# Residual graph-network layer with edge MLP, mean aggregation and node MLP

A Trainium2 kernel in raw Bass, and a series of changes to it. Each change is traced through the code, then its result is given.

The kernel normalises node features into `h_sb`, projects them into `p_sb` and stores them as a DRAM `table`. A main loop of 51 steps with eight slots each covers 403 live groups of 512 edges: sync loads edge attributes and a 64-row window of `table`, and the tensor engine runs two MLP layers and sums edges of equal source through the masks in `S`. The scalar engine evacuates PSUM, the vector engine builds one-hots, masks and `idx`, and gpsimd scatter-adds `scat` into four copies of `sums`; a second branch, chosen by `mode`, gathers table rows when a group's destinations leave the window. A final loop over 13 chunks adds the four copies, divides by the count, applies the node MLP and adds `x_sb`. Named semaphores with explicit counts order every hand-off, and ring buffers and PSUM banks are reused only behind such waits.

## The inputs

The reference program's inputs, by name, type and shape:

~~~text
x: float32 [6250, 64]
src: int32 [206250]
dst: int32 [206250]
edge_attr_64: float32 [206250, 64]
L0_gnn_u: float32 [16, 32]
L0_gnn_W1: float32 [128, 128]
L0_gnn_b1: float32 [128]
L0_gnn_W2: float32 [128, 128]
L0_gnn_b2: float32 [128]
L0_gnn_Wa: float32 [128, 224]
L0_gnn_ba: float32 [128]
L0_gnn_Wb: float32 [64, 128]
L0_gnn_bb: float32 [64]
~~~

## The kernel

This version passes the check below.

~~~python
import concourse.bass as bass
from concourse import mybir
from contextlib import ExitStack
N, E, D, H, DU = 6250, 206250, 64, 128, 32
P = 128
TILE = 128
TPG = 4
GE = TILE * TPG
UNROLL = 8
STEPS = -(-E // (GE * UNROLL))
NG = -(-E // GE)
NT = NG * TPG
PAIRS = -(-NG // 2)
WIN = 64
GPP = 4
RB = -(-N // (P * 4)) * 4
NROWS = P * RB
RCH = 4
NCH = RB // RCH
HALVES = [(0, 7), (7, NCH)]
C = H + 1
SCRAP = N
GRING, GLEAD = 4, 3
NACC = 4
OLAG = 8
NSETS = 4
EPS = 1e-5
assert NG <= P * GPP and N + P < NROWS and N + WIN <= NROWS
def build(nc, x, src_cols, dst_cols, src_rows, dst_rows, ea, u, w1t, b1, w2t, b2, wat, ba, wbt, bb, out):
    f32, bf16, i32 = mybir.dt.float32, mybir.dt.bfloat16, mybir.dt.int32
    ALU = mybir.AluOpType
    ACT = mybir.ActivationFunctionType
    AX = mybir.AxisListType
    ds = bass.ds
    table = nc.dram_tensor("p_table", (NROWS, H), f32, kind="Internal").ap()
    sums = nc.dram_tensor("sums", (NSETS * NROWS, C), f32, kind="Internal").ap()
    ctx = ExitStack()
    with ctx:
        def sb(name, shape, dt):
            return ctx.enter_context(nc.sbuf_tensor(name, shape, dt))
        def sem(name):
            return ctx.enter_context(nc.semaphore(name))
        x_sb = sb("x_sb", [P, RB, D], f32)
        h_sb = sb("h_sb", [P, RB, D], f32)
        o_sb = h_sb
        hT = sb("hT", [P, NCH, RCH // 2, P], f32)
        sq = sb("sq", [P, RB, D], f32)
        RW = GPP * GE
        KC = RCH * C
        regA = sb("regA", [P, max(2 * RW, 4 * 2 * GE + 4 * TPG * C + GRING * TPG * H)], f32)
        src_ri = regA[:, 0:RW].bitcast(i32).rearrange("p (b e) -> p b e", e=GE)
        src_rf = regA[:, 0:RW].rearrange("p (b e) -> p b e", e=GE)
        dst_ri = regA[:, RW:2 * RW].bitcast(i32).rearrange("p (b e) -> p b e", e=GE)
        R = regA[:, 0:4 * 2 * GE].rearrange("p (q e) -> p q e", q=UNROLL)
        o1 = 4 * 2 * GE
        scat = regA[:, o1:o1 + 4 * TPG * C].rearrange("p (s t c) -> p s t c", s=4, c=C)
        o2 = o1 + 4 * TPG * C
        X = regA[:, o2:o2 + GRING * TPG * H].rearrange("p (s t f) -> p s t f", s=GRING, f=H)
        regB = sb("regB", [P, max(RB * H, NACC * NSETS * KC)], f32)
        p_sb = regB[:, 0:RB * H].rearrange("p (r f) -> p r f", f=H)
        SA = regB[:, 0:NACC * NSETS * KC].rearrange("p (s k c) -> p s k c", s=NACC, k=NSETS)
        srcH = sb("srcH", [P, GPP, GE], bf16)
        srcL = sb("srcL", [P, GPP, GE], bf16)
        dstR = sb("dstR", [P, GPP, GE], bf16)
        far = sq.rearrange("p r f -> p (r f)")[:, 0:RW // 2].bitcast(bf16)
        srcI = sb("srcI", [P, NT], i32)
        srcF = sb("srcF", [P, NT], f32)
        home = sb("home", [P, NT], f32)
        toscrap = sb("toscrap", [P, NT], f32)
        dstI = sb("dstI", [P, NT], i32)
        base = sb("base", [1, P * GPP], i32)
        L = sb("L", [P, UNROLL, H], f32)
        S = sb("S", [P, 4, TPG, TILE], f32)
        h1 = sb("h1", [P, 2, GE], f32)
        h2 = sb("h2", [P, 2, TPG, C], f32)
        cnt = sb("cnt", [P, UNROLL, TPG], f32)
        extra = sb("extra", [P, 2, TPG], f32)
        idx = sb("idx", [P, UNROLL, TPG], i32)
        gidx = sb("gidx", [P, GRING, TPG], i32)
        zeros = sb("zeros", [P, C * 10], f32)
        ident = sb("ident", [P, P], f32)
        tri = sb("tri", [P, P], f32)
        onesf = sb("onesf", [P, P], f32)
        onesb = sb("onesb", [P, P], bf16)
        sel = sb("sel", [P, P], bf16)
        winrow = sb("winrow", [P, 1], f32)
        oh_row = sb("oh_row", [P, 1], f32)
        scrapc = sb("scrapc", [P, 1], f32)
        epsc = sb("epsc", [P, 1], f32)
        midc = sb("midc", [P, 2], f32)
        tabrow = sb("tabrow", [P, TPG], f32)
        w1x = sb("w1x", [P, 2, H], f32)
        w2 = sb("w2", [H, H], f32)
        wax = sb("wax", [P, 2, H], f32)
        waa = sb("waa", [H, H], f32)
        wau = sb("wau", [DU, H], f32)
        wb = sb("wb", [H, D], f32)
        u0 = sb("u0", [DU, 1], f32)
        b1b = sb("b1b", [P, H], f32)
        b2b = sb("b2b", [P, H], f32)
        b2w = sb("b2w", [P, 2, H], f32)
        b2p = sb("b2p", [P, 3, H], bf16)
        b2R = sb("b2R", [P, TPG, H], bf16)
        bac = sb("bac", [H, 1], f32)
        biasz = sb("biasz", [H, 1], f32)
        bbb = sb("bbb", [P, D], f32)
        stat = sb("stat", [P, 5, RB], f32)
        viol = sb("viol", [P, 6], f32)
        mode = sb("mode", [1, 1], i32)
        rc = sb("rc", [P, 2, RCH], f32)
        def take(width, at=[0]):
            at[0] += width
            return regA[:, at[0] - width:at[0]]
        s2 = take(2 * 2 * KC).rearrange("p (s k) -> p s k", s=2)
        s1 = take(KC)
        agg = take(2 * GE).rearrange("p (s r f) -> p s r f", s=2, f=H)
        aggT = take(2 * GE).rearrange("p (s e) -> p s e", s=2)
        zT = take(2 * GE).rearrange("p (s e) -> p s e", s=2)
        bank = ctx.enter_context(nc.psum_tensor("bank", [P, 8, 512], f32))
        psDst, psSrc = bank[:, 0, :], bank[:, 1, :]
        def psL1(s):
            return bank[:, 2 + s, :]
        def psL2(s):
            return bank[:, 4 + s, :]
        psSum = bank[:, 6:8, 0:2 * C]
        x_in = [sem(f"x_in{n}") for n in range(2)]
        src_rows_in = sem("src_rows_in")
        dst_rows_in = sem("dst_rows_in")
        src_cols_in = sem("src_cols_in")
        dst_cols_in = sem("dst_cols_in")
        base_in = sem("base_in")
        w1_in = sem("w1_in")
        w2_in = sem("w2_in")
        b2_in = sem("b2_in")
        wz_in = sem("wz_in")
        consts = sem("consts")
        zeroed = sem("zeroed")
        sums_zeroed = sem("sums_zeroed")
        dve_step = sem("dve_step")
        act_step = sem("act_step")
        ln_centred = sem("ln_centred")
        ln_squared = sem("ln_squared")
        ln_var = sem("ln_var")
        ln_std = sem("ln_std")
        h_ready = sem("h_ready")
        hT_psum = sem("hT_psum")
        hT_ready = sem("hT_ready")
        p_psum = sem("p_psum")
        p_ready = sem("p_ready")
        table_stored = sem("table_stored")
        far_ready = sem("far_ready")
        viol_sum = sem("viol_sum")
        mode_ready = sem("mode_ready")
        src_high = sem("src_high")
        srcL_ready = sem("srcL_ready")
        dstR_ready = sem("dstR_ready")
        srcF_ready = sem("srcF_ready")
        toscrap_ready = sem("toscrap_ready")
        home_ready = sem("home_ready")
        sel_ready = sem("sel_ready")
        b2_ready = sem("b2_ready")
        xbb_ready = sem("xbb_ready")
        zb_psum = sem("zb_psum")
        biasz_ready = sem("biasz_ready")
        ea_in = [sem(f"ea_in{q}") for q in range(4)]
        win_in = [sem(f"win_in{q}") for q in range(UNROLL)]
        bcast_done = sem("bcast_done")
        oh_ready = sem("oh_ready")
        mask_ready = sem("mask_ready")
        extra_ready = sem("extra_ready")
        idx_ready = sem("idx_ready")
        l1_done = sem("l1_done")
        h1_ready = sem("h1_ready")
        l2_done = sem("l2_done")
        h2_ready = sem("h2_ready")
        sum_done = sem("sum_done")
        scat_ready = sem("scat_ready")
        added = [sem(f"added{k}") for k in range(NSETS)]
        gidx_ready = sem("gidx_ready")
        gathered = [sem(f"gathered{s}") for s in range(GRING)]
        acc_in = [sem(f"acc_in{s}") for s in range(NACC)]
        s2_done = sem("s2_done")
        s1_done = sem("s1_done")
        agg_ready = sem("agg_ready")
        aggT_psum = sem("aggT_psum")
        aggT_ready = sem("aggT_ready")
        z_psum = sem("z_psum")
        z_ready = sem("z_ready")
        o_psum = sem("o_psum")
        o_ready = sem("o_ready")
        stored = sem("stored")
        block = ctx.enter_context(nc.Block())
        def live(i, j):
            return not isinstance(i, int) or 0 <= UNROLL * i + j < NG
        def wait(eng, s, value):
            if not isinstance(value, int) or value > 0:
                eng.wait_ge(s, value)
        def run_steps(eng, step, lead, lag):
            for j in range(-lead, UNROLL):
                step(0, j)
            with eng.Fori(1, STEPS - 1) as i:
                for j in range(UNROLL):
                    step(i, j)
            for j in range(UNROLL + lag):
                step(STEPS - 1, j)
        @block.sync
        def _(sp):
            x_v = x.rearrange("(p r) f -> p r f", p=P)
            for n, (c0, c1) in enumerate(HALVES):
                sp.dma_start(x_sb[:, RCH * c0:RCH * c1, :], x_v[:, RCH * c0:RCH * c1, :]).then_inc(x_in[n], 16)
            sp.dma_start(dst_ri, dst_rows).then_inc(dst_rows_in, 16)
            sp.dma_start(src_ri, src_rows).then_inc(src_rows_in, 16)
            sp.wait_ge(consts, 12)
            for q in range(2):
                sp.dma_start(w1x[q * D:(q + 1) * D, q, :], w1t[0:D, :]).then_inc(w1_in, 16)
            sp.dma_start(b1b[:, :], b1.partition_broadcast(P)).then_inc(w1_in, 16)
            sp.dma_start(L[0:D, :, :], w1t[D:2 * D, :].unsqueeze(1).broadcast_to([D, UNROLL, H])).then_inc(w2_in, 16)
            sp.dma_start(w2[:, :], w2t).then_inc(w2_in, 16)
            with nc.allow_non_contiguous_dma("first dst of each group"):
                sp.dma_start(base[0:1, :], dst_rows[:, :, 0:1].rearrange("(a s) b o -> a (s b o)", a=1)).then_inc(base_in, 16)
            def zero(k):
                sp.dma_start(sums[k * NROWS // 2:(k + 1) * NROWS // 2, :].rearrange("(p a b) c -> p a (b c)", p=P, b=2),
                             zeros[:, 0:2 * C].unsqueeze(1).broadcast_to([P, RB // 4, 2 * C])).then_inc(sums_zeroed, 16)
            def store_p(n):
                c0, c1 = HALVES[n]
                sp.wait_ge(p_ready, c1)
                sp.dma_start(table_v[:, RCH * c0:RCH * c1, :], p_sb[:, RCH * c0:RCH * c1, :]).then_inc(table_stored, 16)
            table_v = table.rearrange("(p r) f -> p r f", p=P)
            sp.wait_ge(zeroed, 1)
            for k in range(4):
                zero(k)
            store_p(0)
            store_p(1)
            sp.wait_ge(srcL_ready, 1)
            sp.wait_ge(dstR_ready, 1)
            sp.wait_ge(base_in, 16)
            sp.wait_ge(w2_in, 32)
            def step(i, j):
                if not live(i, j):
                    return
                g = UNROLL * i + j
                if j % 2 == 0:
                    wait(sp, l1_done, g - UNROLL + 2)
                    sp.dma_start(R[0:D, j:j + 2, :], ea[ds(4 * i + j // 2, 1)].rearrange("o f (q e) -> (o f) q e", q=2)).then_inc(ea_in[j // 2], 16)
                wait(sp, l1_done, g - UNROLL + 1)
                wait(sp, table_stored, 32)
                row = sp.value_load(base[0:1, ds(g, 1)], min_val=0, max_val=N - 1)
                sp.dma_start(L[D:P, j, :], table[ds(row, WIN), :]).then_inc(win_in[j], 16)
                if isinstance(i, int) and i == 0 and j % 2 == 1:
                    zero(4 + j // 2)
            run_steps(sp, step, 0, 0)
            for k in range(NSETS):
                sp.wait_ge(added[k], 16 * -(-(NT - k) // NSETS))
            sums_v = sums.rearrange("(k p r) c -> p k (r c)", k=NSETS, p=P)
            out_v = out.rearrange("(p r) f -> p r f", p=P)
            for c in range(NCH + OLAG):
                if c < NCH:
                    wait(sp, s2_done, c - NACC + 1)
                    sp.dma_start(SA[:, c % NACC, :, :], sums_v[:, :, c * KC:(c + 1) * KC]).then_inc(acc_in[c % NACC], 16)
                if c >= OLAG:
                    n = c - OLAG
                    sp.wait_ge(o_ready, n + 1)
                    sp.dma_start(out_v[:, RCH * n:RCH * (n + 1), :], o_sb[:, RCH * n:RCH * (n + 1), :]).then_inc(stored, 16)
            sp.wait_ge(stored, 16 * NCH)
        @block.gpsimd
        def _(pool):
            nc.gpsimd.memset(ident[:, :], 0.0).then_inc(consts, 1)
            nc.gpsimd.memset(tri[:, :], 1.0).then_inc(consts, 1)
            nc.gpsimd.memset(onesf[:, :], 1.0).then_inc(consts, 1)
            nc.gpsimd.memset(onesb[:, :], 1.0).then_inc(consts, 1)
            nc.gpsimd.memset(h2[:, :, :, H:C], 1.0).then_inc(consts, 1)
            nc.gpsimd.memset(w1x[:, :, :], 0.0).then_inc(consts, 1)
            nc.gpsimd.memset(wax[:, :, :], 0.0).then_inc(consts, 1)
            nc.gpsimd.iota(winrow[:, :], [[0, 1]], base=-D, channel_multiplier=1, allow_small_or_imprecise_dtypes=True).then_inc(consts, 1)
            nc.gpsimd.iota(scrapc[:, :], [[0, 1]], base=SCRAP, channel_multiplier=1, allow_small_or_imprecise_dtypes=True).then_inc(consts, 1)
            nc.gpsimd.iota(tabrow[:, :], [[NROWS, TPG]], base=0, channel_multiplier=0, allow_small_or_imprecise_dtypes=True).then_inc(consts, 1)
            pool.wait_ge(consts, 10)
            nc.gpsimd.affine_select(out=ident[:, :], in_=ident[:, :], compare_op=ALU.not_equal, fill=1.0, base=0,
                                    pattern=[[-1, P]], channel_multiplier=1).then_inc(consts, 1)
            nc.gpsimd.affine_select(out=tri[:, :], in_=tri[:, :], compare_op=ALU.is_ge, fill=0.0, base=0,
                                    pattern=[[-1, P]], channel_multiplier=1).then_inc(consts, 1)
            pool.wait_ge(consts, 12)
            pool.wait_ge(ln_centred, 2)
            pool.wait_ge(wz_in, 16 * 8)
            nc.gpsimd.tensor_tensor(x_sb[:, :, :], x_sb[:, :, :], bbb[:, :].unsqueeze(1).broadcast_to([P, RB, D]), ALU.add).then_inc(xbb_ready, 1)
            pool.wait_ge(src_high, 2)
            nc.gpsimd.tensor_tensor(srcL[:, :, :], src_rf, srcH[:, :, :], ALU.subtract).then_inc(srcL_ready, 1)
            pool.wait_ge(srcF_ready, 1)
            nc.gpsimd.tensor_tensor(home[:, :].rearrange("p (g t) -> p g t", t=TPG), srcF[:, :].rearrange("p (g t) -> p g t", t=TPG),
                                    tabrow[:, :].unsqueeze(1).broadcast_to([P, NG, TPG]), ALU.add).then_inc(home_ready, 1)
            pool.wait_ge(mode_ready, 1)
            pool.wait_ge(table_stored, 32)
            pool.wait_ge(sums_zeroed, 16 * 2 * NSETS)
            nought = pool.alloc_register("nought")
            bound = pool.alloc_register("bound")
            pool.wait_ge(zeroed, 1)
            pool.reg_load(nought, zeros[0:1, 0:1].bitcast(i32))
            def step(i, j, general):
                if general and live(i, j + GLEAD):
                    s = (j + GLEAD) % GRING
                    n = UNROLL * i + j + GLEAD
                    wait(pool, gathered[s], 16 * TPG * (UNROLL // GRING * i + (j + GLEAD) // GRING))
                    wait(pool, l1_done, n - GRING + 1)
                    nc.gpsimd.tensor_copy(gidx[:, s, :], dstI[:, ds(TPG * n, TPG)]).then_inc(gidx_ready, 1)
                    pool.wait_ge(gidx_ready, n + 1)
                    pool.reg_add(bound, nought, NROWS - 1)
                    for t in range(TPG):
                        nc.gpsimd.indirect_dma_start(out=X[:, s, t, :], out_offset=None, in_=table,
                                                     in_offset=bass.IndirectOffsetOnAxis(ap=gidx[:, s, t:t + 1], axis=0), bounds_check=bound).then_inc(gathered[s], 16)
                if not live(i, j) or j < 0:
                    return
                g = UNROLL * i + j
                for t in range(TPG):
                    k = (TPG * j + t) % NSETS
                    wait(pool, added[k], 16 * (UNROLL * TPG // NSETS * i + (TPG * j + t) // NSETS))
                    if t == 0:
                        pool.wait_ge(idx_ready, g + 1)
                        pool.wait_ge(scat_ready, g + 1)
                    pool.reg_add(bound, nought, NSETS * NROWS - 1)
                    nc.gpsimd.indirect_dma_start(out=sums, out_offset=bass.IndirectOffsetOnAxis(ap=idx[:, j, t:t + 1], axis=0),
                                                 in_=scat[:, j % 4, t, :], in_offset=None, bounds_check=bound,
                                                 compute_op=ALU.add).then_inc(added[k], 16)
            general = pool.value_load(mode[0:1, 0:1], min_val=0, max_val=1)
            with pool.If(general == 0):
                run_steps(pool, lambda i, j: step(i, j, False), 0, 0)
            with pool.If(general == 1):
                nc.gpsimd.dma_start(dstI[:, :], dst_cols).then_inc(dst_cols_in, 16)
                pool.wait_ge(dst_cols_in, 16)
                run_steps(pool, lambda i, j: step(i, j, True), GLEAD, 0)
            for c in range(NCH):
                s = c % NACC
                pool.wait_ge(acc_in[s], 16 * (c // NACC + 1))
                wait(pool, s1_done, c - 1)
                nc.gpsimd.tensor_tensor(s2[:, c % 2, :], SA[:, s, 0:2, :].rearrange("p k c -> p (k c)"), SA[:, s, 2:4, :].rearrange("p k c -> p (k c)"), ALU.add).then_inc(s2_done, 1)
        @block.scalar
        def _(act):
            act.dma_start(b2b[:, :], b2.partition_broadcast(P)).then_inc(b2_in, 16)
            act.dma_start(srcI[:, :], src_cols).then_inc(src_cols_in, 16)
            act.wait_ge(consts, 12)
            for q in range(2):
                act.dma_start(wax[q * D:(q + 1) * D, q, :], wat[0:D, :]).then_inc(wz_in, 16)
            act.dma_start(waa[:, :], wat[D:D + H, :]).then_inc(wz_in, 16)
            act.dma_start(wau[:, :], wat[D + H:D + H + DU, :]).then_inc(wz_in, 16)
            act.dma_start(wb[:, :], wbt).then_inc(wz_in, 16)
            with nc.allow_non_contiguous_dma("two columns of a float per partition"):
                act.dma_start(u0[:, :], u[0:1, :].rearrange("a k -> k a")).then_inc(wz_in, 16)
                act.dma_start(bac[:, :], ba.rearrange("(k a) -> k a", a=1)).then_inc(wz_in, 16)
            act.dma_start(bbb[:, :], bb.partition_broadcast(P)).then_inc(wz_in, 16)
            act.wait_ge(ln_centred, 1)
            (a0, a1), (a2, a3) = [(RCH * c0, RCH * c1) for c0, c1 in HALVES]
            nc.scalar.activation(sq[:, a0:a1, :], h_sb[:, a0:a1, :], ACT.Square).then_inc(ln_squared, 1)
            act.wait_ge(ln_centred, 2)
            nc.scalar.activation(sq[:, a2:a3, :], h_sb[:, a2:a3, :], ACT.Square).then_inc(ln_squared, 1)
            act.wait_ge(ln_var, 1)
            nc.scalar.activation(stat[:, 2, a0:a1], stat[:, 1, a0:a1], ACT.Sqrt, bias=epsc[:, :], scale=1.0 / D).then_inc(ln_std, 1)
            act.wait_ge(ln_var, 2)
            nc.scalar.activation(stat[:, 2, a2:a3], stat[:, 1, a2:a3], ACT.Sqrt, bias=epsc[:, :], scale=1.0 / D).then_inc(ln_std, 1)
            act.wait_ge(src_rows_in, 16)
            nc.scalar.activation(srcH[:, :, :], src_ri, ACT.Copy).then_inc(src_high, 1)
            act.wait_ge(src_high, 1)
            nc.scalar.activation(src_rf, src_ri, ACT.Copy).then_inc(src_high, 1)
            for c in range(NCH):
                act.wait_ge(hT_psum, c + 1)
                nc.scalar.activation(hT[:, c, :, :], bank[:, c % 2, 0:RCH // 2 * P].rearrange("p (q e) -> p q e", e=P), ACT.Copy).then_inc(hT_ready, 1)
            act.wait_ge(dstR_ready, 1)
            act.wait_ge(zeroed, 4)
            nc.scalar.activation(far, dstR[:, :, :].rearrange("p b e -> p (b e)"), ACT.Abs, bias=midc[:, 0:1]).then_inc(act_step, 1)
            act.wait_ge(act_step, 1)
            nc.scalar.activation(far, far, ACT.Relu, bias=midc[:, 1:2], accum_out=viol[:, 1:2]).then_inc(far_ready, 1)
            act.wait_ge(far_ready, 1)
            act.wait_ge(src_cols_in, 16)
            nc.scalar.activation(srcF[:, :], srcI[:, :], ACT.Copy).then_inc(srcF_ready, 1)
            act.wait_ge(srcF_ready, 1)
            act.wait_ge(consts, 12)
            nc.scalar.activation(toscrap[:, :], srcF[:, :], ACT.Identity, bias=scrapc[:, :], scale=-1.0).then_inc(toscrap_ready, 1)
            act.wait_ge(zb_psum, 1)
            nc.scalar.activation(biasz[:, :], bank[:, 6, 0:1], ACT.Identity, bias=bac[:, :]).then_inc(biasz_ready, 1)
            def step(i, j):
                if live(i, j):
                    g = UNROLL * i + j
                    act.wait_ge(l1_done, g + 1)
                    wait(act, l2_done, g - 1)
                    nc.scalar.activation(h1[:, j % 2, :], psL1(j % 2), ACT.Relu).then_inc(h1_ready, 1)
                if live(i, j - 1):
                    g = UNROLL * i + j - 1
                    act.wait_ge(l2_done, g + 1)
                    wait(act, sum_done, g - 1)
                    nc.scalar.activation(h2[:, (j - 1) % 2, :, 0:H], psL2((j - 1) % 2).rearrange("p (t f) -> p t f", t=TPG), ACT.Relu).then_inc(h2_ready, 1)
                if live(i, j - 2):
                    g = UNROLL * i + j - 2
                    act.wait_ge(sum_done, g + 1)
                    for t in range(TPG):
                        n = TPG * (j - 2 - 4) + t
                        wait(act, added[n % NSETS], 16 * (UNROLL * TPG // NSETS * i + n // NSETS + 1))
                    nc.scalar.activation(scat[:, (j - 2) % 4, :, :].rearrange("p (a t) c -> p a (t c)", a=2), psSum, ACT.Copy).then_inc(scat_ready, 1)
            run_steps(act, step, 0, 2)
            for c in range(NCH + 2):
                if c < NCH:
                    act.wait_ge(aggT_psum, c + 1)
                    if c >= 2:
                        act.wait_ge(z_psum, c - 1)
                    nc.scalar.activation(aggT[:, c % 2, :], bank[:, c % 2, :], ACT.Copy).then_inc(aggT_ready, 1)
                if 1 <= c <= NCH:
                    act.wait_ge(z_psum, c)
                    if c >= 3:
                        act.wait_ge(o_psum, c - 2)
                    nc.scalar.activation(zT[:, (c - 1) % 2, :], bank[:, 2 + (c - 1) % 2, :], ACT.Relu, bias=biasz[:, :]).then_inc(z_ready, 1)
        @block.vector
        def _(dve):
            V = nc.vector
            count = [0]
            def link(ins):
                count[0] += 1
                ins.then_inc(dve_step, 1)
                dve.wait_ge(dve_step, count[0])
            half = (WIN - 1) / 2
            V.memset(zeros[:, :], 0.0).then_inc(zeroed, 1)
            V.memset(epsc[:, :], EPS).then_inc(zeroed, 1)
            V.memset(midc[:, 0:1], -half)
            V.memset(midc[:, 1:2], -half - 0.5).then_inc(zeroed, 1)
            V.memset(viol[:, :], 0.0).then_inc(zeroed, 1)
            for n, (c0, c1) in enumerate(HALVES):
                r0, r1 = RCH * c0, RCH * c1
                dve.wait_ge(x_in[n], 16)
                link(V.tensor_reduce(stat[:, 0, r0:r1], x_sb[:, r0:r1, :], axis=AX.X, op=ALU.add))
                link(V.tensor_scalar(stat[:, 3, r0:r1], stat[:, 0, r0:r1], 1.0 / D, None, ALU.mult))
                V.tensor_tensor(h_sb[:, r0:r1, :], x_sb[:, r0:r1, :], stat[:, 3, r0:r1].unsqueeze(2).broadcast_to([P, r1 - r0, D]), ALU.subtract).then_inc(ln_centred, 1)
            for n, (c0, c1) in enumerate(HALVES):
                r0, r1 = RCH * c0, RCH * c1
                dve.wait_ge(ln_squared, n + 1)
                V.tensor_reduce(stat[:, 1, r0:r1], sq[:, r0:r1, :], axis=AX.X, op=ALU.add).then_inc(ln_var, 1)
            for n, (c0, c1) in enumerate(HALVES):
                r0, r1 = RCH * c0, RCH * c1
                dve.wait_ge(ln_std, n + 1)
                link(V.reciprocal(stat[:, 4, r0:r1], stat[:, 2, r0:r1]))
                V.scalar_tensor_tensor(out=h_sb[:, r0:r1, :], in0=h_sb[:, r0:r1, :], scalar=0.0, in1=stat[:, 4, r0:r1].unsqueeze(2).broadcast_to([P, r1 - r0, D]),
                                       op0=ALU.max, op1=ALU.mult).then_inc(h_ready, 1)
            dve.wait_ge(dst_rows_in, 16)
            V.tensor_tensor(dstR[:, :, :], dst_ri, dst_ri[:, :, 0:1].broadcast_to([P, GPP, GE]), ALU.subtract).then_inc(dstR_ready, 1)
            dve.wait_ge(consts, 12)
            dve.wait_ge(b2_in, 16)
            V.tensor_copy(sel[:, :], ident[:, :]).then_inc(sel_ready, 1)
            link(V.tensor_copy(b2p[:, 0, :], b2b[:, :]))
            link(V.tensor_tensor(b2w[:, 0, :], b2b[:, :], b2p[:, 0, :], ALU.subtract))
            link(V.tensor_copy(b2p[:, 1, :], b2w[:, 0, :]))
            link(V.tensor_tensor(b2w[:, 1, :], b2w[:, 0, :], b2p[:, 1, :], ALU.subtract))
            link(V.tensor_copy(b2p[:, 2, :], b2w[:, 1, :]))
            link(V.tensor_scalar(b2w[:, 0, :], b2p[:, 0, :], ident[:, 0:1], None, ALU.mult))
            link(V.scalar_tensor_tensor(out=b2w[:, 1, :], in0=b2p[:, 1, :], scalar=ident[:, 1:2], in1=b2w[:, 0, :], op0=ALU.mult, op1=ALU.add))
            link(V.scalar_tensor_tensor(out=b2w[:, 0, :], in0=b2p[:, 2, :], scalar=ident[:, 2:3], in1=b2w[:, 1, :], op0=ALU.mult, op1=ALU.add))
            V.tensor_copy(b2R[:, :, :], b2w[:, 0, :].unsqueeze(1).broadcast_to([P, TPG, H])).then_inc(b2_ready, 1)
            dve.wait_ge(w1_in, 48)
            for c in range(NCH):
                dve.wait_ge(p_psum, c + 1)
                V.tensor_tensor(p_sb[:, RCH * c:RCH * (c + 1), :], bank[:, 2 + c % 2, :].rearrange("p (r f) -> p r f", r=RCH),
                                b1b[:, :].unsqueeze(1).broadcast_to([P, RCH, H]), ALU.add).then_inc(p_ready, 1)
            dve.wait_ge(viol_sum, 1)
            link(V.tensor_scalar(viol[:, 2:3], bank[:, 7, 0:1], 0.0, None, ALU.is_gt))
            V.tensor_copy(mode[0:1, 0:1], viol[0:1, 2:3]).then_inc(mode_ready, 1)
            link(V.scalar_tensor_tensor(out=oh_row[:, :], in0=viol[:, 2:3], scalar=-1e6, in1=winrow[:, :], op0=ALU.mult, op1=ALU.add))
            dve.wait_ge(srcF_ready, 1)
            dve.wait_ge(toscrap_ready, 1)
            dve.wait_ge(home_ready, 1)
            def step(i, j):
                if live(i, j):
                    g = UNROLL * i + j
                    dve.wait_ge(bcast_done, g + 1)
                    wait(dve, l1_done, g - UNROLL + 1)
                    V.tensor_scalar(R[D:P, j, :], psDst[D:P, :], oh_row[D:P, :], None, ALU.is_equal).then_inc(oh_ready, 1)
                    wait(dve, sum_done, g - 3)
                    for t in range(TPG):
                        mask = V.scalar_tensor_tensor(out=S[:, j % 4, t, :], in0=psSrc[:, t * TILE:(t + 1) * TILE], scalar=srcF[:, ds(TPG * g + t, 1)],
                                                      in1=tri[:, :], op0=ALU.is_equal, op1=ALU.mult, accum_out=cnt[:, j, t:t + 1])
                    mask.then_inc(mask_ready, 1)
                if live(i, j - 1):
                    g = UNROLL * i + j - 1
                    dve.wait_ge(mask_ready, g + 1)
                    wait(dve, idx_ready, g - 1)
                    V.scalar_tensor_tensor(out=extra[:, (j - 1) % 2, :], in0=cnt[:, (j - 1) % UNROLL, :], scalar=1.5, in1=toscrap[:, ds(TPG * g, TPG)],
                                           op0=ALU.is_gt, op1=ALU.mult).then_inc(extra_ready, 1)
                if live(i, j - 2):
                    g = UNROLL * i + j - 2
                    dve.wait_ge(extra_ready, g + 1)
                    wait(dve, scat_ready, g - 3)
                    V.tensor_tensor(idx[:, (j - 2) % UNROLL, :], extra[:, (j - 2) % 2, :], home[:, ds(TPG * g, TPG)], ALU.add).then_inc(idx_ready, 1)
            run_steps(dve, step, 0, 2)
            dve.wait_ge(xbb_ready, 1)
            for c in range(NCH + 3):
                if c < NCH:
                    dve.wait_ge(s2_done, c + 1)
                    V.tensor_tensor(s1, s2[:, c % 2, 0:KC], s2[:, c % 2, KC:2 * KC], ALU.add).then_inc(s1_done, 1)
                    dve.wait_ge(s1_done, c + 1)
                    s1v = s1.rearrange("p (r c) -> p r c", r=RCH)
                    link(V.tensor_scalar(rc[:, 0, :], s1v[:, :, H], 1.0, None, ALU.max))
                    link(V.reciprocal(rc[:, 1, :], rc[:, 0, :]))
                    wait(dve, aggT_psum, c - 1)
                    V.tensor_tensor(agg[:, c % 2, :, :], s1v[:, :, 0:H], rc[:, 1, :].unsqueeze(2).broadcast_to([P, RCH, H]), ALU.mult).then_inc(agg_ready, 1)
                    dve.wait_ge(agg_ready, c + 1)
                if c >= 3:
                    n = c - 3
                    dve.wait_ge(o_psum, n + 1)
                    V.tensor_tensor(o_sb[:, RCH * n:RCH * (n + 1), :], bank[:, 4 + n % 2, 0:RCH * D].rearrange("p (r f) -> p r f", r=RCH),
                                    x_sb[:, RCH * n:RCH * (n + 1), :], ALU.add).then_inc(o_ready, 1)
        @block.tensor
        def _(pe):
            T = nc.tensor
            pe.wait_ge(consts, 12)
            pe.wait_ge(w1_in, 48)
            for c in range(NCH + 1):
                if c < NCH:
                    for n, (c0, _) in enumerate(HALVES):
                        if c == c0:
                            pe.wait_ge(h_ready, n + 1)
                    if c >= 2:
                        pe.wait_ge(hT_ready, c - 1)
                    for q in range(RCH // 2):
                        r = RCH * c + 2 * q
                        last = T.transpose(bank[:, c % 2, q * P:(q + 1) * P], h_sb[:, r:r + 2, :].rearrange("p r f -> p (r f)"), ident[:, :])
                    last.then_inc(hT_psum, 1)
                if c >= 1:
                    n = c - 1
                    pe.wait_ge(hT_ready, n + 1)
                    if n >= 2:
                        pe.wait_ge(p_ready, n - 1)
                    for q in range(RCH // 2):
                        last = T.matmul(bank[:, 2 + n % 2, 2 * q * H:2 * (q + 1) * H], hT[:, n, q, :], w1x[:, :, :].rearrange("p s f -> p (s f)"), start=True, stop=True)
                    last.then_inc(p_psum, 1)
            pe.wait_ge(far_ready, 1)
            T.matmul(bank[:, 7, 0:1], onesf[:, :], viol[:, 1:2], start=True, stop=True).then_inc(viol_sum, 1)
            pe.wait_ge(wz_in, 16 * 8)
            T.matmul(bank[:, 6, 0:1], wau[:, :], u0[:, :], start=True, stop=True).then_inc(zb_psum, 1)
            pe.wait_ge(sel_ready, 1)
            pe.wait_ge(b2_ready, 1)
            pe.wait_ge(srcL_ready, 1)
            pe.wait_ge(dstR_ready, 1)
            pe.wait_ge(w2_in, 32)
            pe.wait_ge(mode_ready, 1)
            pe.wait_ge(biasz_ready, 1)
            pe.wait_ge(p_ready, NCH)
            def step(i, j, general):
                if live(i, j) and j >= 0:
                    g = UNROLL * i + j
                    pe.wait_ge(oh_ready, g + 1)
                    pe.wait_ge(ea_in[j // 2], 16 * (i + 1))
                    pe.wait_ge(win_in[j], 16 * (i + 1))
                    wait(pe, h1_ready, g - 1)
                    if not general:
                        T.matmul(psL1(j % 2), L[:, j, :], R[:, j, :], start=True, stop=True).then_inc(l1_done, 1)
                    else:
                        T.matmul(psL1(j % 2), L[:, j, :], R[:, j, :], start=True, stop=False)
                        pe.wait_ge(gathered[j % GRING], 16 * TPG * (UNROLL // GRING * i + j // GRING + 1))
                        for t in range(TPG):
                            last = T.matmul(psL1(j % 2)[:, t * TILE:(t + 1) * TILE], X[:, j % GRING, t, :], ident[:, :], start=False, stop=t == TPG - 1)
                        last.then_inc(l1_done, 1)
                if live(i, j - 1) and j - 1 >= -1:
                    g = UNROLL * i + j - 1
                    s = (j - 1) % 2
                    pe.wait_ge(h1_ready, g + 1)
                    wait(pe, h2_ready, g - 1)
                    T.matmul(psL2(s), onesb[:, :], b2R[:, :, :].rearrange("p t f -> p (t f)"), start=True, stop=False)
                    for t in range(TPG):
                        last = T.matmul(psL2(s)[:, t * H:(t + 1) * H], h1[:, s, t * TILE:(t + 1) * TILE], w2[:, :], start=False, stop=t == TPG - 1)
                    last.then_inc(l2_done, 1)
                if live(i, j - 2):
                    g = UNROLL * i + j - 2
                    pe.wait_ge(h2_ready, g + 1)
                    pe.wait_ge(mask_ready, g + 1)
                    wait(pe, scat_ready, g)
                    for t in range(TPG):
                        last = T.matmul(bank[:, 6 + t // 2, (t % 2) * C:(t % 2 + 1) * C], S[:, (j - 2) % 4, t, :], h2[:, (j - 2) % 2, t, :], start=True, stop=True)
                    last.then_inc(sum_done, 1)
                if live(i, j + 2):
                    g = UNROLL * i + j + 2
                    b = (j + 2) % GPP
                    col = UNROLL // GPP * i + (j + 2) // GPP
                    one = sel[:, ds(col, 1)].broadcast_to([P, P])
                    wait(pe, oh_ready, g)
                    T.matmul(psDst, one, dstR[:, b, :], start=True, stop=True)
                    wait(pe, mask_ready, g)
                    T.matmul(psSrc, one, srcH[:, b, :], start=True, stop=False)
                    T.matmul(psSrc, one, srcL[:, b, :], start=False, stop=True).then_inc(bcast_done, 1)
            general = pe.value_load(mode[0:1, 0:1], min_val=0, max_val=1)
            with pe.If(general == 0):
                run_steps(pe, lambda i, j: step(i, j, False), 2, 2)
            with pe.If(general == 1):
                run_steps(pe, lambda i, j: step(i, j, True), 2, 2)
            pe.wait_ge(scat_ready, NG)
            for c in range(NCH + 2):
                if c < NCH:
                    pe.wait_ge(agg_ready, c + 1)
                    if c >= 2:
                        pe.wait_ge(aggT_ready, c - 1)
                    for r in range(RCH):
                        last = T.transpose(bank[:, c % 2, r * P:(r + 1) * P], agg[:, c % 2, r, :], ident[:, :])
                    last.then_inc(aggT_psum, 1)
                if 1 <= c <= NCH:
                    n = c - 1
                    pe.wait_ge(aggT_ready, n + 1)
                    if n >= 2:
                        pe.wait_ge(z_ready, n - 1)
                    T.matmul(bank[:, 2 + n % 2, :], waa[:, :], aggT[:, n % 2, :], start=True, stop=False)
                    for s in range(2):
                        z_half = bank[:, 2 + n % 2, :].rearrange("p (q s e) -> p q s e", q=RCH // 2, s=2)[:, :, s, :]
                        last = T.matmul(z_half, wax[:, s, :], hT[:, n, :, :], start=False, stop=s == 1)
                    last.then_inc(z_psum, 1)
                if c >= 2:
                    n = c - 2
                    pe.wait_ge(z_ready, n + 1)
                    if n >= 2:
                        pe.wait_ge(o_ready, n - 1)
                    for r in range(RCH):
                        last = T.matmul(bank[:, 4 + n % 2, r * D:(r + 1) * D], zT[:, n % 2, r * P:(r + 1) * P], wb[:, :], start=True, stop=True)
                    last.then_inc(o_psum, 1)
def kernel(x, src, dst, edge_attr_64, L0_gnn_u, L0_gnn_W1, L0_gnn_b1, L0_gnn_W2, L0_gnn_b2, L0_gnn_Wa, L0_gnn_ba, L0_gnn_Wb, L0_gnn_bb):
    import numpy as np
    import concourse.bacc as bacc
    from concourse.bass_utils import run_bass_kernel_spmd
    def pad(a, n, fill):
        a = np.asarray(a)
        return np.concatenate([a, np.full((n - a.shape[0],) + a.shape[1:], fill, a.dtype)])
    rows = P * GPP * GE
    src_p = pad(src, rows, NROWS - 1)
    dst_p = pad(dst, rows, N - 1)
    arrays = {
        "x": pad(x, NROWS, 0),
        "src_cols": np.ascontiguousarray(src_p[:NT * TILE].reshape(NT, TILE).T),
        "dst_cols": np.ascontiguousarray(dst_p[:NT * TILE].reshape(NT, TILE).T),
        "src_rows": src_p.reshape(P, GPP, GE),
        "dst_rows": dst_p.reshape(P, GPP, GE),
        "ea": np.ascontiguousarray(pad(edge_attr_64, PAIRS * 2 * GE, 0).reshape(PAIRS, 2 * GE, D).transpose(0, 2, 1)),
        "u": np.asarray(L0_gnn_u),
        "w1t": np.ascontiguousarray(np.asarray(L0_gnn_W1).T),
        "b1": np.asarray(L0_gnn_b1),
        "w2t": np.ascontiguousarray(np.asarray(L0_gnn_W2).T),
        "b2": np.asarray(L0_gnn_b2),
        "wat": np.ascontiguousarray(np.asarray(L0_gnn_Wa).T),
        "ba": np.asarray(L0_gnn_ba),
        "wbt": np.ascontiguousarray(np.asarray(L0_gnn_Wb).T),
        "bb": np.asarray(L0_gnn_bb),
    }
    nc = bacc.Bacc("TRN2", target_bir_lowering=False, num_devices=1)
    args = {}
    for name, a in arrays.items():
        args[name] = nc.dram_tensor(f"in_{name}", a.shape, mybir.dt.from_np(a.dtype), kind="ExternalInput").ap()
    out = nc.dram_tensor("out", (NROWS, D), mybir.dt.float32, kind="ExternalOutput").ap()
    build(nc, out=out, **args)
    r = run_bass_kernel_spmd(nc, [{f"in_{name}": a for name, a in arrays.items()}], core_ids=[0])
    return r.results[0]["out"][:N]
~~~

## The check

Each version is built for the chip and then run in the instruction-level simulator with its race detector on. The run must end, and the outputs must be finite and agree with the reference within bounds. A version can fail by a data race (a PSUM bank conflict among them), a semaphore race, a deadlock, NaN or inf, wrong values, a read of memory that it has not written, or a refusal by the build. The simulator fills memory that was never written with NaN and refuses most reads of bytes that still belong to an earlier tile.

## Change 1, to the kernel above

~~~diff
--- before.py
+++ after.py
@@ -493,19 +493,22 @@
                     s1v = s1.rearrange("p (r c) -> p r c", r=RCH)
                     link(V.tensor_scalar(rc[:, 0, :], s1v[:, :, H], 1.0, None, ALU.max))
                     link(V.reciprocal(rc[:, 1, :], rc[:, 0, :]))
-                    wait(dve, aggT_psum, c - 1)
+                    if c >= 2:
+                        dve.wait_ge(aggT_psum, c - 1)
                     V.tensor_tensor(agg[:, c % 2, :, :], s1v[:, :, 0:H], rc[:, 1, :].unsqueeze(2).broadcast_to([P, RCH, H]), ALU.mult).then_inc(agg_ready, 1)
                     dve.wait_ge(agg_ready, c + 1)
-                if c >= 3:
-                    n = c - 3
+                if c >= 2:
+                    n = c - 2
                     dve.wait_ge(o_psum, n + 1)
                     V.tensor_tensor(o_sb[:, RCH * n:RCH * (n + 1), :], bank[:, 4 + n % 2, 0:RCH * D].rearrange("p (r f) -> p r f", r=RCH),
                                     x_sb[:, RCH * n:RCH * (n + 1), :], ALU.add).then_inc(o_ready, 1)
         @block.tensor
         def _(pe):
             T = nc.tensor
-            pe.wait_ge(consts, 12)
-            pe.wait_ge(w1_in, 48)
+            pe.wait_ge(consts, 10)
+            pe.wait_ge(w1_in, 32)
+            pe.wait_ge(far_ready, 1)
+            T.matmul(bank[:, 7, 0:1], onesf[:, :], viol[:, 1:2], start=True, stop=True).then_inc(viol_sum, 1)
             for c in range(NCH + 1):
                 if c < NCH:
                     for n, (c0, _) in enumerate(HALVES):
@@ -513,21 +516,18 @@
                             pe.wait_ge(h_ready, n + 1)
                     if c >= 2:
                         pe.wait_ge(hT_ready, c - 1)
-                    for q in range(RCH // 2):
-                        r = RCH * c + 2 * q
-                        last = T.transpose(bank[:, c % 2, q * P:(q + 1) * P], h_sb[:, r:r + 2, :].rearrange("p r f -> p (r f)"), ident[:, :])
+                    for r in range(RCH):
+                        last = T.transpose(bank[0:D, c % 2, r * P:(r + 1) * P], h_sb[:, RCH * c + r, :], ident[:, :])
                     last.then_inc(hT_psum, 1)
                 if c >= 1:
                     n = c - 1
                     pe.wait_ge(hT_ready, n + 1)
                     if n >= 2:
                         pe.wait_ge(p_ready, n - 1)
-                    for q in range(RCH // 2):
-                        last = T.matmul(bank[:, 2 + n % 2, 2 * q * H:2 * (q + 1) * H], hT[:, n, q, :], w1x[:, :, :].rearrange("p s f -> p (s f)"), start=True, stop=True)
+                    for r in range(RCH):
+                        last = T.matmul(bank[:, 2 + n % 2, r * H:(r + 1) * H], hT[:, n * GE + r * P:n * GE + (r + 1) * P], w1x[:, :], start=True, stop=True)
                     last.then_inc(p_psum, 1)
-            pe.wait_ge(far_ready, 1)
-            T.matmul(bank[:, 7, 0:1], onesf[:, :], viol[:, 1:2], start=True, stop=True).then_inc(viol_sum, 1)
-            pe.wait_ge(wz_in, 16 * 8)
+            pe.wait_ge(wz_in, 16 * 7)
             T.matmul(bank[:, 6, 0:1], wau[:, :], u0[:, :], start=True, stop=True).then_inc(zb_psum, 1)
             pe.wait_ge(sel_ready, 1)
             pe.wait_ge(b2_ready, 1)
~~~

The change shortens the output lag, lowers three startup waits in the tensor block, moves the `viol_sum` matmul first and rewrites the transposes and `p_psum` matmuls per row. Two things are to be checked: whether `far_ready` can be reached before the tensor block issues the transposes behind `hT_psum`, and whether the new `hT` and `w1x` slices fit the shapes those buffers are declared with.

In the scalar block, the activation that increments `far_ready` stands below the loop that runs `act.wait_ge(hT_psum, c + 1)` for all 13 values of `c`. Only the tensor block's transposes increment `hT_psum`, and they now stand below `pe.wait_ge(far_ready, 1)`. Each side would wait for the other, so a run could not end.

`hT` is declared `[P, NCH, RCH // 2, P]`, that is 128, 13, 2, 128. For `n = 0` and `r = 0` the new slice takes 0 to 128 on a dimension of 13, and `w1x[:, :]` still has three dimensions. That place is faulty too.

Both lines sit in the tensor block, which is built after the vector block, where a third fault is met first. The vector loop is still `for c in range(NCH + 3)`, so `c` reaches 15. With `n = c - 2` the last trip has `n = 13`, and `o_sb[:, RCH * n:RCH * (n + 1), :]` asks for rows 52 to 56. `o_sb` is `h_sb`, which has `RB = 52` rows, so the build refuses this slice.

Verdict: the build refuses it.

Result: the version was refused by the build.

~~~text
IndexError: slice (Some(52), Some(56), None) for dimension 1 is out of range [0, 52] for [128, 52, 64]
  line 646, in kernel: build(nc, out=out, **args)
  line 408, in build: @block.vector
  line 503, in _: V.tensor_tensor(o_sb[:, RCH * n:RCH * (n + 1), :], bank[:, 4 + n % 2, 0:RCH * D].rearrange("p (r f) -> p r f", r=RCH),
~~~

## Change 2, to the kernel above

~~~diff
--- before.py
+++ after.py
@@ -227,10 +227,13 @@
                 sp.dma_start(table_v[:, RCH * c0:RCH * c1, :], p_sb[:, RCH * c0:RCH * c1, :]).then_inc(table_stored, 16)
             table_v = table.rearrange("(p r) f -> p r f", p=P)
             sp.wait_ge(zeroed, 1)
-            for k in range(4):
+            for k in range(5):
                 zero(k)
             store_p(0)
+            zero(5)
             store_p(1)
+            zero(6)
+            zero(7)
             sp.wait_ge(srcL_ready, 1)
             sp.wait_ge(dstR_ready, 1)
             sp.wait_ge(base_in, 16)
@@ -246,8 +249,6 @@
                 wait(sp, table_stored, 32)
                 row = sp.value_load(base[0:1, ds(g, 1)], min_val=0, max_val=N - 1)
                 sp.dma_start(L[D:P, j, :], table[ds(row, WIN), :]).then_inc(win_in[j], 16)
-                if isinstance(i, int) and i == 0 and j % 2 == 1:
-                    zero(4 + j // 2)
             run_steps(sp, step, 0, 0)
             for k in range(NSETS):
                 sp.wait_ge(added[k], 16 * -(-(NT - k) // NSETS))
@@ -290,6 +291,7 @@
                                     tabrow[:, :].unsqueeze(1).broadcast_to([P, NG, TPG]), ALU.add).then_inc(home_ready, 1)
             pool.wait_ge(mode_ready, 1)
             pool.wait_ge(table_stored, 32)
+            pool.wait_ge(dst_cols_in, 16)
             pool.wait_ge(sums_zeroed, 16 * 2 * NSETS)
             nought = pool.alloc_register("nought")
             bound = pool.alloc_register("bound")
@@ -324,8 +326,6 @@
             with pool.If(general == 0):
                 run_steps(pool, lambda i, j: step(i, j, False), 0, 0)
             with pool.If(general == 1):
-                nc.gpsimd.dma_start(dstI[:, :], dst_cols).then_inc(dst_cols_in, 16)
-                pool.wait_ge(dst_cols_in, 16)
                 run_steps(pool, lambda i, j: step(i, j, True), GLEAD, 0)
             for c in range(NCH):
                 s = c % NACC
@@ -346,6 +346,7 @@
                 act.dma_start(u0[:, :], u[0:1, :].rearrange("a k -> k a")).then_inc(wz_in, 16)
                 act.dma_start(bac[:, :], ba.rearrange("(k a) -> k a", a=1)).then_inc(wz_in, 16)
             act.dma_start(bbb[:, :], bb.partition_broadcast(P)).then_inc(wz_in, 16)
+            act.dma_start(dstI[:, :], dst_cols).then_inc(dst_cols_in, 16)
             act.wait_ge(ln_centred, 1)
             (a0, a1), (a2, a3) = [(RCH * c0, RCH * c1) for c0, c1 in HALVES]
             nc.scalar.activation(sq[:, a0:a1, :], h_sb[:, a0:a1, :], ACT.Square).then_inc(ln_squared, 1)
@@ -504,7 +505,7 @@
         @block.tensor
         def _(pe):
             T = nc.tensor
-            pe.wait_ge(consts, 12)
+            pe.wait_ge(consts, 11)
             pe.wait_ge(w1_in, 48)
             for c in range(NCH + 1):
                 if c < NCH:
@@ -601,7 +602,7 @@
                     T.matmul(bank[:, 2 + n % 2, :], waa[:, :], aggT[:, n % 2, :], start=True, stop=False)
                     for s in range(2):
                         z_half = bank[:, 2 + n % 2, :].rearrange("p (q s e) -> p q s e", q=RCH // 2, s=2)[:, :, s, :]
-                        last = T.matmul(z_half, wax[:, s, :], hT[:, n, :, :], start=False, stop=s == 1)
+                        last = T.matmul(z_half, wax[s * D:(s + 1) * D, :], hT[s * D:(s + 1) * D, n, :, :], start=False, stop=s == 1)
                     last.then_inc(z_psum, 1)
                 if c >= 2:
                     n = c - 2
~~~

The change zeroes `sums` before the main loop, loads `dstI` from the scalar queue, lowers the tensor block's `consts` wait to 11 and slices `wax` and `hT` by partition half. Two things are to be checked: whether `consts` at 11 means `ident` is final before the first transpose, and whether `wax[s * D:(s + 1) * D, :]` is a legal stationary operand matching `z_half`.

`consts` receives ten increments from memsets and iotas, then one each from the `affine_select` on `ident` and on `tri`. The tensor block's next line is `pe.wait_ge(w1_in, 48)`. All three DMAs that feed `w1_in` are issued below `sp.wait_ge(consts, 12)`, and 48 needs every one of them. So all twelve constants are complete before the first transpose reads `ident`, whatever the count of 11 would allow alone. This place holds.

`wax` is declared `[P, 2, H]`. The slice `wax[s * D:(s + 1) * D, :]` restricts dimension 0 and keeps the other two, giving 64 partitions and a free size of 2 × 128 = 256. A matmul computes `lhsT.T @ rhs`, so this stationary operand asks for 256 output partitions. `z_half` has 128, and the array itself is 128 wide, so the build refuses the `last = T.matmul(z_half, ...)` call.

The same pair would also put stationary operands at partitions 0 and 64, two row tiles writing one bank with no wait between them. Only a run would meet that, and the build stops first.

Verdict: the build refuses it.

Result: the version was refused by the build.

~~~text
AssertionError: matmul output partition dimension mismatch: expected 256 (lhsT free dimension), but got 128
  line 647, in kernel: build(nc, out=out, **args)
  line 505, in build: @block.tensor
  line 605, in _: last = T.matmul(z_half, wax[s * D:(s + 1) * D, :], hT[s * D:(s + 1) * D, n, :, :], start=False, stop=s == 1)
~~~

## Change 3, to the kernel above

~~~diff
--- before.py
+++ after.py
@@ -227,10 +227,13 @@
                 sp.dma_start(table_v[:, RCH * c0:RCH * c1, :], p_sb[:, RCH * c0:RCH * c1, :]).then_inc(table_stored, 16)
             table_v = table.rearrange("(p r) f -> p r f", p=P)
             sp.wait_ge(zeroed, 1)
-            for k in range(4):
+            for k in range(5):
                 zero(k)
             store_p(0)
+            zero(5)
             store_p(1)
+            zero(6)
+            zero(7)
             sp.wait_ge(srcL_ready, 1)
             sp.wait_ge(dstR_ready, 1)
             sp.wait_ge(base_in, 16)
@@ -246,8 +249,6 @@
                 wait(sp, table_stored, 32)
                 row = sp.value_load(base[0:1, ds(g, 1)], min_val=0, max_val=N - 1)
                 sp.dma_start(L[D:P, j, :], table[ds(row, WIN), :]).then_inc(win_in[j], 16)
-                if isinstance(i, int) and i == 0 and j % 2 == 1:
-                    zero(4 + j // 2)
             run_steps(sp, step, 0, 0)
             for k in range(NSETS):
                 sp.wait_ge(added[k], 16 * -(-(NT - k) // NSETS))
@@ -290,6 +291,7 @@
                                     tabrow[:, :].unsqueeze(1).broadcast_to([P, NG, TPG]), ALU.add).then_inc(home_ready, 1)
             pool.wait_ge(mode_ready, 1)
             pool.wait_ge(table_stored, 32)
+            pool.wait_ge(dst_cols_in, 16)
             pool.wait_ge(sums_zeroed, 16 * 2 * NSETS)
             nought = pool.alloc_register("nought")
             bound = pool.alloc_register("bound")
@@ -324,8 +326,6 @@
             with pool.If(general == 0):
                 run_steps(pool, lambda i, j: step(i, j, False), 0, 0)
             with pool.If(general == 1):
-                nc.gpsimd.dma_start(dstI[:, :], dst_cols).then_inc(dst_cols_in, 16)
-                pool.wait_ge(dst_cols_in, 16)
                 run_steps(pool, lambda i, j: step(i, j, True), GLEAD, 0)
             for c in range(NCH):
                 s = c % NACC
@@ -346,6 +346,7 @@
                 act.dma_start(u0[:, :], u[0:1, :].rearrange("a k -> k a")).then_inc(wz_in, 16)
                 act.dma_start(bac[:, :], ba.rearrange("(k a) -> k a", a=1)).then_inc(wz_in, 16)
             act.dma_start(bbb[:, :], bb.partition_broadcast(P)).then_inc(wz_in, 16)
+            act.dma_start(dstI[:, :], dst_cols).then_inc(dst_cols_in, 16)
             act.wait_ge(ln_centred, 1)
             (a0, a1), (a2, a3) = [(RCH * c0, RCH * c1) for c0, c1 in HALVES]
             nc.scalar.activation(sq[:, a0:a1, :], h_sb[:, a0:a1, :], ACT.Square).then_inc(ln_squared, 1)
~~~

The change issues all eight `zero` calls before the main loop and moves the `dstI` load from the general branch to the scalar queue, with an unconditional `dst_cols_in` wait. Two things are to be checked: whether every row of `sums` is zeroed before the first scatter-add can touch it, and whether `dstI` has landed before `gidx` is copied from it, with `dst_cols_in` reached on both branches.

Each `zero(k)` writes `NROWS // 2` = 3328 rows, so the eight calls cover 26624 rows, which is `NSETS * NROWS`. Each adds 16 to `sums_zeroed`, and `pool.wait_ge(sums_zeroed, 16 * 2 * NSETS)` asks for 128, the full count of all eight. That wait stands above both branches, hence above every scatter-add. Sync reaches the last calls after `store_p(0)` and `store_p(1)`, which wait on `p_ready` up to 13. Those counts come from the vector and tensor blocks, and nothing on their way waits for `sums_zeroed`. Every row is zeroed first, and the wait is reachable.

`dstI` has one writer, the scalar queue's `act.dma_start(dstI[:, :], dst_cols)`, which adds 16 to `dst_cols_in`. It is issued under no condition. The only semaphore wait above it in that block is `act.wait_ge(consts, 12)`, whose increments gpsimd makes before its own wait on `dst_cols_in`, so no circle forms. `pool.wait_ge(dst_cols_in, 16)` stands above both `pool.If` blocks, so either branch passes it. The copies from `dstI` into `gidx` follow it and read landed data.

Verdict: it passes the check.

Result: the version passed the check.

## Change 4, on top of change 3

~~~diff
--- before.py
+++ after.py
@@ -91,7 +91,7 @@
         tabrow = sb("tabrow", [P, TPG], f32)
         w1x = sb("w1x", [P, 2, H], f32)
         w2 = sb("w2", [H, H], f32)
-        wax = sb("wax", [P, 2, H], f32)
+        wax = sb("wax", [P, H], f32)
         waa = sb("waa", [H, H], f32)
         wau = sb("wau", [DU, H], f32)
         wb = sb("wb", [H, D], f32)
@@ -210,7 +210,7 @@
                 sp.dma_start(x_sb[:, RCH * c0:RCH * c1, :], x_v[:, RCH * c0:RCH * c1, :]).then_inc(x_in[n], 16)
             sp.dma_start(dst_ri, dst_rows).then_inc(dst_rows_in, 16)
             sp.dma_start(src_ri, src_rows).then_inc(src_rows_in, 16)
-            sp.wait_ge(consts, 12)
+            sp.wait_ge(consts, 11)
             for q in range(2):
                 sp.dma_start(w1x[q * D:(q + 1) * D, q, :], w1t[0:D, :]).then_inc(w1_in, 16)
             sp.dma_start(b1b[:, :], b1.partition_broadcast(P)).then_inc(w1_in, 16)
@@ -271,16 +271,15 @@
             nc.gpsimd.memset(onesb[:, :], 1.0).then_inc(consts, 1)
             nc.gpsimd.memset(h2[:, :, :, H:C], 1.0).then_inc(consts, 1)
             nc.gpsimd.memset(w1x[:, :, :], 0.0).then_inc(consts, 1)
-            nc.gpsimd.memset(wax[:, :, :], 0.0).then_inc(consts, 1)
             nc.gpsimd.iota(winrow[:, :], [[0, 1]], base=-D, channel_multiplier=1, allow_small_or_imprecise_dtypes=True).then_inc(consts, 1)
             nc.gpsimd.iota(scrapc[:, :], [[0, 1]], base=SCRAP, channel_multiplier=1, allow_small_or_imprecise_dtypes=True).then_inc(consts, 1)
             nc.gpsimd.iota(tabrow[:, :], [[NROWS, TPG]], base=0, channel_multiplier=0, allow_small_or_imprecise_dtypes=True).then_inc(consts, 1)
-            pool.wait_ge(consts, 10)
+            pool.wait_ge(consts, 9)
             nc.gpsimd.affine_select(out=ident[:, :], in_=ident[:, :], compare_op=ALU.not_equal, fill=1.0, base=0,
                                     pattern=[[-1, P]], channel_multiplier=1).then_inc(consts, 1)
             nc.gpsimd.affine_select(out=tri[:, :], in_=tri[:, :], compare_op=ALU.is_ge, fill=0.0, base=0,
                                     pattern=[[-1, P]], channel_multiplier=1).then_inc(consts, 1)
-            pool.wait_ge(consts, 12)
+            pool.wait_ge(consts, 11)
             pool.wait_ge(ln_centred, 2)
             pool.wait_ge(wz_in, 16 * 8)
             nc.gpsimd.tensor_tensor(x_sb[:, :, :], x_sb[:, :, :], bbb[:, :].unsqueeze(1).broadcast_to([P, RB, D]), ALU.add).then_inc(xbb_ready, 1)
@@ -336,9 +335,8 @@
         def _(act):
             act.dma_start(b2b[:, :], b2.partition_broadcast(P)).then_inc(b2_in, 16)
             act.dma_start(srcI[:, :], src_cols).then_inc(src_cols_in, 16)
-            act.wait_ge(consts, 12)
-            for q in range(2):
-                act.dma_start(wax[q * D:(q + 1) * D, q, :], wat[0:D, :]).then_inc(wz_in, 16)
+            act.dma_start(wax[0:D, :], wat[0:D, :]).then_inc(wz_in, 16)
+            act.dma_start(wax[D:2 * D, :], wat[0:D, :]).then_inc(wz_in, 16)
             act.dma_start(waa[:, :], wat[D:D + H, :]).then_inc(wz_in, 16)
             act.dma_start(wau[:, :], wat[D + H:D + H + DU, :]).then_inc(wz_in, 16)
             act.dma_start(wb[:, :], wbt).then_inc(wz_in, 16)
@@ -372,7 +370,7 @@
             act.wait_ge(src_cols_in, 16)
             nc.scalar.activation(srcF[:, :], srcI[:, :], ACT.Copy).then_inc(srcF_ready, 1)
             act.wait_ge(srcF_ready, 1)
-            act.wait_ge(consts, 12)
+            act.wait_ge(consts, 11)
             nc.scalar.activation(toscrap[:, :], srcF[:, :], ACT.Identity, bias=scrapc[:, :], scale=-1.0).then_inc(toscrap_ready, 1)
             act.wait_ge(zb_psum, 1)
             nc.scalar.activation(biasz[:, :], bank[:, 6, 0:1], ACT.Identity, bias=bac[:, :]).then_inc(biasz_ready, 1)
@@ -438,7 +436,7 @@
                                        op0=ALU.max, op1=ALU.mult).then_inc(h_ready, 1)
             dve.wait_ge(dst_rows_in, 16)
             V.tensor_tensor(dstR[:, :, :], dst_ri, dst_ri[:, :, 0:1].broadcast_to([P, GPP, GE]), ALU.subtract).then_inc(dstR_ready, 1)
-            dve.wait_ge(consts, 12)
+            dve.wait_ge(consts, 11)
             dve.wait_ge(b2_in, 16)
             V.tensor_copy(sel[:, :], ident[:, :]).then_inc(sel_ready, 1)
             link(V.tensor_copy(b2p[:, 0, :], b2b[:, :]))
@@ -505,7 +503,7 @@
         @block.tensor
         def _(pe):
             T = nc.tensor
-            pe.wait_ge(consts, 12)
+            pe.wait_ge(consts, 11)
             pe.wait_ge(w1_in, 48)
             for c in range(NCH + 1):
                 if c < NCH:
@@ -602,7 +600,7 @@
                     T.matmul(bank[:, 2 + n % 2, :], waa[:, :], aggT[:, n % 2, :], start=True, stop=False)
                     for s in range(2):
                         z_half = bank[:, 2 + n % 2, :].rearrange("p (q s e) -> p q s e", q=RCH // 2, s=2)[:, :, s, :]
-                        last = T.matmul(z_half, wax[:, s, :], hT[:, n, :, :], start=False, stop=s == 1)
+                        last = T.matmul(z_half, wax[s * D:(s + 1) * D, :], hT[s * D:(s + 1) * D, n, :, :], start=False, stop=s == 1)
                     last.then_inc(z_psum, 1)
                 if c >= 2:
                     n = c - 2
~~~

The change stores `wax` as one `[P, H]` buffer with the weights in both partition halves, drops its memset, lowers the `consts` counts and contracts each half separately. Two things are to be checked: whether every remaining `consts` wait matches the increments its readers depend on, and whether the `wax` and `hT` halves line up in partitions and give `z_half` the same sum.

Without the `wax` memset, gpsimd issues six memsets and three iotas, nine increments, then two `affine_select` calls, eleven in all. The waits now read 9 before the selects and 11 in every block. The two `wax` DMAs fill all 128 partitions and need no memset, and `wz_in` still totals 128. The counts agree.

In `hT`, partitions 0-63 hold the features of the even row of a pair and 64-127 those of the odd row. Each `wax` half meets its `hT` half on the same 64 partitions, so the arithmetic of `z_half` is right. The ordering is not. The stationary operands start at partitions 0 and 64, which makes the two matmuls different row tiles, and both write `bank[:, 2 + n % 2, :]` on all 128 partitions.

The Trainium skill, "PSUM — Partial Sum Buffer", states that different row tiles may not access one bank at the same time and that software must order them; disjoint columns do not help. No wait stands between `s = 0` and `s = 1`. At `n = 0` both write 256 columns in bank 2, an unordered collision.

Verdict: it fails with a data race.

Result: the version failed with a data race.

~~~text
PsumBankConflict: PSUM bank conflict (core 0): PE WRITE(bank) and the earlier PE WRITE(bank) both use PSUM bank 2, partitions 0-31, and nothing orders them: the earlier instruction is PE instruction #5303 and engine PE is only synchronized with PE instructions through #5297. PSUM collision: two Tensor Engine matmuls from different row tiles (stationary operands at SBUF partitions 0 and 64, tiling mode 64x128) write the same PSUM bank quadrant (partitions 0-127 and 0-127) without ordering. The PE array runs different row tiles of one tiling mode concurrently; on trn2 this is NRT error 1004 (PSUM_COLLISION) at 4 or more fp32 columns per matmul and silently wrong sums at 1-2 columns. Order the two with a semaphore wait, or put them on different banks. (neuron-cc's scheduler fences such pairs, in a pass concourse does not run; Tile serializes the accesses to each PSUM bank.)
[cut]
~~~

## Change 5, on top of change 3

~~~diff
--- before.py
+++ after.py
@@ -275,12 +275,12 @@
             nc.gpsimd.iota(winrow[:, :], [[0, 1]], base=-D, channel_multiplier=1, allow_small_or_imprecise_dtypes=True).then_inc(consts, 1)
             nc.gpsimd.iota(scrapc[:, :], [[0, 1]], base=SCRAP, channel_multiplier=1, allow_small_or_imprecise_dtypes=True).then_inc(consts, 1)
             nc.gpsimd.iota(tabrow[:, :], [[NROWS, TPG]], base=0, channel_multiplier=0, allow_small_or_imprecise_dtypes=True).then_inc(consts, 1)
-            pool.wait_ge(consts, 10)
+            pool.wait_ge(consts, 9)
             nc.gpsimd.affine_select(out=ident[:, :], in_=ident[:, :], compare_op=ALU.not_equal, fill=1.0, base=0,
                                     pattern=[[-1, P]], channel_multiplier=1).then_inc(consts, 1)
             nc.gpsimd.affine_select(out=tri[:, :], in_=tri[:, :], compare_op=ALU.is_ge, fill=0.0, base=0,
                                     pattern=[[-1, P]], channel_multiplier=1).then_inc(consts, 1)
-            pool.wait_ge(consts, 12)
+            pool.wait_ge(consts, 11)
             pool.wait_ge(ln_centred, 2)
             pool.wait_ge(wz_in, 16 * 8)
             nc.gpsimd.tensor_tensor(x_sb[:, :, :], x_sb[:, :, :], bbb[:, :].unsqueeze(1).broadcast_to([P, RB, D]), ALU.add).then_inc(xbb_ready, 1)
~~~

The change lowers the two `consts` waits in the gpsimd block from 10 to 9 and from 12 to 11, leaving the increments and the other engines' waits alone. Two things are to be checked: whether `consts` at 9 means the memsets of `ident` and `tri` are complete before each `affine_select`, and whether `tabrow` is complete before the `home` addition reads it.

Gpsimd issues ten constants in this order: memsets of `ident`, `tri`, `onesf`, `onesb`, `h2`, `w1x` and `wax`, then iotas of `winrow`, `scrapc` and `tabrow`. Each adds one to `consts`, and no other engine does. The Trainium skill, "GPSIMD Engine Reference", states that each core takes instructions in turn and that an instruction completes only when all eight cores have signalled. A later constant therefore cannot count before an earlier one. A count of 9 means the first nine are complete, and `ident` and `tri` are the first two. Only `tabrow` may still be running, and neither `affine_select` touches it. Both read finished memsets.

The `affine_select` on `ident` makes the eleventh increment and the one on `tri` the twelfth. `pool.wait_ge(consts, 11)` passes once the first eleven are complete, and `tabrow` is the tenth. The addition into `home` stands below that wait, so its read of `tabrow` is ordered. Only `tri` can be unfinished there, and gpsimd does not read it again. Twelve increments still arrive for the other blocks' waits.

Verdict: it passes the check.

Result: the version passed the check.

## Change 6, on top of change 3

~~~diff
--- before.py
+++ after.py
@@ -372,7 +372,7 @@
             act.wait_ge(src_cols_in, 16)
             nc.scalar.activation(srcF[:, :], srcI[:, :], ACT.Copy).then_inc(srcF_ready, 1)
             act.wait_ge(srcF_ready, 1)
-            act.wait_ge(consts, 12)
+            act.wait_ge(consts, 11)
             nc.scalar.activation(toscrap[:, :], srcF[:, :], ACT.Identity, bias=scrapc[:, :], scale=-1.0).then_inc(toscrap_ready, 1)
             act.wait_ge(zb_psum, 1)
             nc.scalar.activation(biasz[:, :], bank[:, 6, 0:1], ACT.Identity, bias=bac[:, :]).then_inc(biasz_ready, 1)
@@ -438,7 +438,7 @@
                                        op0=ALU.max, op1=ALU.mult).then_inc(h_ready, 1)
             dve.wait_ge(dst_rows_in, 16)
             V.tensor_tensor(dstR[:, :, :], dst_ri, dst_ri[:, :, 0:1].broadcast_to([P, GPP, GE]), ALU.subtract).then_inc(dstR_ready, 1)
-            dve.wait_ge(consts, 12)
+            dve.wait_ge(consts, 11)
             dve.wait_ge(b2_in, 16)
             V.tensor_copy(sel[:, :], ident[:, :]).then_inc(sel_ready, 1)
             link(V.tensor_copy(b2p[:, 0, :], b2b[:, :]))
~~~

The change lowers the `consts` wait from 12 to 11 in the scalar block before `toscrap` and in the vector block before `sel`. Two things are to be checked: whether `consts` at 11 means the `affine_select` on `ident` is complete before the vector block reads it, and whether the `affine_select` on `tri` is ordered before the masks in `step` read `tri`.

`ident` gets its final value from the first `affine_select`, and `tri` from the second; together with ten earlier constants they bring `consts` to 12. Before the vector block reaches `dve.wait_ge(consts, 11)`, it has passed `dve.wait_ge(ln_squared, n + 1)` for both halves. The `ACT.Square` activations that increment `ln_squared` stand below the scalar block's first `act.wait_ge(consts, 12)`, which this diff leaves in place. So `consts` is already 12 when the vector block copies `ident` into `sel`, and `ident` is complete.

The masks in `step` read `tri` as `in1`. The same chain through `ln_squared` places them after the twelfth increment. A second chain does too: `dve.wait_ge(home_ready, 1)` stands directly above `step`, and gpsimd issues the addition that raises `home_ready` below its own `pool.wait_ge(consts, 12)`. `tri` is final before any mask.

The lowered scalar wait guards `scrapc`, written by one of the ten earlier constants. That block has already waited for 12 at its top, and nothing lowers `consts`, so the read for `toscrap` is ordered as well.

Verdict: it passes the check.

Result: the version passed the check.
